# A change to a kernel

A Trainium2 kernel in Tile for eight cores. Each change is traced through the code before it is run; then its result is given, and at the end why.

## The inputs

From the reference program:

~~~python
kernel_name = 'mk_xattn_ffn_d1_seqx_r4_c7e211'
~~~

The reference program's inputs, by name, type and shape, before any split over the cores:

~~~text
x: bfloat16 [4, 512, 1024]
ctx_4096: bfloat16 [4, 64, 1024]
L0_xattn_Wq: bfloat16 [1536, 1024]
L0_xattn_Wk: bfloat16 [384, 1024]
L0_xattn_Wv: bfloat16 [384, 1024]
L0_xattn_Wo: bfloat16 [1024, 1536]
L0_ffn_w_gate: bfloat16 [2752, 1024]
L0_ffn_w_up: bfloat16 [2752, 1024]
L0_ffn_w_down: bfloat16 [1024, 2752]
~~~

## The kernel

This version passes the check below.

~~~python
from contextlib import ExitStack
from concourse import mybir, bass
from concourse.masks import make_identity
from concourse.libnrt import PhysicalAddress, get_dma_mask_from_physical, logical_to_physical_core_id
BF = mybir.dt.bfloat16
F32 = mybir.dt.float32
I8 = mybir.dt.int8
ALU = mybir.AluOpType
AF = mybir.ActivationFunctionType
X = mybir.AxisListType.X
POOL = mybir.EngineType.Pool
SCALE = 96.0 ** -0.5
GROUPS = [list(range(8))]
def input_shard_spec():
    eight = ("core_a", "core_b", "hbm")
    return {
        "x": (("core_a", "core_b"), None, None),
        "ctx_4096": (("core_a", "core_b"), None, None),
        "L0_xattn_Wq": ("hbm", None),
        "L0_xattn_Wk": ("hbm", None),
        "L0_xattn_Wv": ("hbm", None),
        "L0_xattn_Wo": (eight, None),
        "L0_ffn_w_gate": (eight, None),
        "L0_ffn_w_up": (eight, None),
        "L0_ffn_w_down": (eight, None),
    }
def kernel(tc, ins, outs):
    nc = tc.nc
    out = outs[0]
    x, ctx = ins["x"], ins["ctx_4096"]
    Wq, Wk, Wv, Wo = (ins["L0_xattn_" + n] for n in ("Wq", "Wk", "Wv", "Wo"))
    Wg, Wu, Wd = (ins["L0_ffn_w_" + n] for n in ("gate", "up", "down"))
    V, S, G, T = nc.vector, nc.scalar, nc.gpsimd, nc.tensor
    es = ExitStack()
    P0 = es.enter_context(tc.sbuf_pool(name="p0", bufs=1))
    idt = P0.tile([128, 128], BF, name="idt")
    make_identity(nc, idt[:])
    half = P0.tile([128, 1], F32, name="half")
    G.memset(half[:], -0.5)
    gu_all = [P0.tile([128, 8, 8, 344], BF, name="gu_all%d" % i) for i in range(2)]
    x1 = [P0.tile([128, 1024], F32, name="x1_%d" % c) for c in range(2)]
    xqT = [P0.tile([128, 8, 128], BF, name="xqT%d" % c) for c in range(2)]
    sx = [P0.tile([128, 1], F32, name="sx%d" % c) for c in range(2)]
    wsend = [P0.tile([128, 2752], BF, name="ws%d" % i) for i in range(2)]
    dsend = P0.tile([128, 22, 128], BF, name="dsend")
    def layernorm(pool, src, dst):
        st = pool.tile([128, 12], F32, name="bnst", bufs=3)
        mv = pool.tile([128, 4], F32, name="bnmv", bufs=3)
        V.bn_stats(st[:, 0:6], src[:, 0:512])
        V.bn_stats(st[:, 6:12], src[:, 512:1024])
        V.bn_aggr(mv[:, 0:2], st[:])
        V.tensor_scalar(mv[:, 2:3], mv[:, 1:2], 1e-5, None, ALU.add)
        G.tensor_tensor(mv[:, 3:4], mv[:, 2:3], half[:], ALU.pow)
        V.tensor_scalar(dst, src, mv[:, 0:1], mv[:, 3:4], ALU.subtract, ALU.mult)
    def absmax_scale(pool, am, s):
        n = s.shape[0]
        inv = pool.tile([128, 1], F32, name="inv", bufs=4)
        V.tensor_scalar(s, am, 1.0 / 127.0, 1e-8, ALU.mult, ALU.max)
        V.reciprocal(inv[0:n, :], s)
        return inv[0:n, :]
    def copy(eng, dst, src):
        if eng == "s":
            S.copy(dst, src)
        else:
            V.tensor_copy(dst, src)
    ae = ExitStack()
    A = ae.enter_context(tc.sbuf_pool(name="att", bufs=1))
    wo_all = A.tile([128, 8, 12, 128], BF, name="wo_all")
    aorecv = [A.tile([128, 1536], BF, name="aorecv%d" % c) for c in range(2)]
    wosend = A.tile([128, 12, 128], BF, name="wosend")
    qT = A.tile([128, 8, 512], BF, name="qT")
    kT = A.tile([128, 2, 576], BF, name="kT")
    v = A.tile([128, 4, 2, 96], BF, name="v")
    vc = A.tile([128, 2, 2, 96], BF, name="vc")
    xo = A.tile([128, 2, 1024], BF, name="xo")
    ee = ExitStack()
    E = ee.enter_context(tc.sbuf_pool(name="early", bufs=1, side="right"))
    PE1 = ee.enter_context(tc.psum_pool(name="ps1", bufs=1))
    pid = nc.sync.partition_id()
    G.memset(vc[:], 0.0)
    G.memset(dsend[:, 21, :], 0.0)
    scratch = gu_all[1][:].rearrange("p r k o -> p (r k o)")
    def slot(i):
        return scratch[:, i * 1024:(i + 1) * 1024]
    def load(a, *parts):
        for (r0, n, w, src) in parts:
            nc.sync.dma_start(out=a[r0:r0 + n, 0:w], in_=src)
        return a
    def bank():
        return PE1.tile([128, 512], F32, name="bk", bufs=8)
    def transpose_blocks(mk, src, rows, dst, ncol=8, evict="s"):
        t = mk()[:].bitcast(BF).rearrange("p (k r) -> p k r", k=8)
        for k in range(ncol):
            T.transpose(t[:, k, 0:rows], src[0:rows, k * 128:(k + 1) * 128], idt[0:rows, 0:rows])
        copy(evict, dst, t[:, 0:ncol, 0:rows])
    xnT = E.tile([128, 8, 640], BF, name="xnT")
    wkT = E.tile([128, 8, 192], BF, name="wkT")
    wvT = E.tile([128, 8, 192], BF, name="wvT")
    xt, wkv, wq = {}, {}, {}
    def load_x(t):
        xt[t] = load(slot(t), (0, 128, 1024, x[0, t * 128:(t + 1) * 128, :]))
    def load_kv(i, g):
        wkv[2 * i + g] = load(slot(5 + 2 * i + g), (0, 96, 1024, (Wk, Wv)[i][g * 96:(g + 1) * 96, :]))
    def load_q(i):
        g, j = i // 3, i % 3
        r0 = (4 * g + 3) * 96 + 32 * j
        wq[i] = load(slot(9 + i), (0, 96, 1024, Wq[(4 * g + j) * 96:(4 * g + j + 1) * 96, :]), (96, 32, 1024, Wq[r0:r0 + 32, :]))
    gu_nat = [[E.tile([128, 1024], BF, name="gun%d%d" % (wi, t)) for t in range(3)] for wi in range(2)]
    dn_nat = E.tile([128, 2752], BF, name="dn")
    wo_nat = scratch[:, 15360:16896]
    def load_gu(wi, t):
        load(gu_nat[wi][t], (0, 128 if t < 2 else 88, 1024, (Wg, Wu)[wi][t * 128:min(344, t * 128 + 128), :]))
    load_x(0)
    load_kv(0, 0)
    load_x(1)
    load_kv(0, 1)
    load_x(2)
    load_q(0)
    load_x(3)
    cx = load(slot(4), (0, 64, 1024, ctx[0]), (64, 64, 1024, ctx[0]))
    load_q(1)
    load_kv(1, 0)
    load_kv(1, 1)
    load_gu(0, 0)
    load_gu(0, 1)
    load_gu(0, 2)
    load_q(2)
    load_gu(1, 0)
    load_q(3)
    load_gu(1, 1)
    load_gu(1, 2)
    load_q(4)
    load_q(5)
    load(dn_nat, (0, 128, 2752, Wd[:, :]))
    load(wo_nat, (0, 128, 1536, Wo[:, :]))
    for c in range(2):
        nc.sync.dma_start(out=xo[:, c, :], in_=x[0, bass.ds((pid % 2) * 128 + c * 256, 128), :])
    def x_trans(t):
        transpose_blocks(bank, xt[t], 128, xnT[:, :, t * 128:(t + 1) * 128], evict="vs"[t % 2])
    def prep_kv(i, wT):
        for g in range(2):
            transpose_blocks(bank, wkv[2 * i + g], 96, wT[:, :, g * 96:(g + 1) * 96], evict="sv"[g])
    wqT = {}
    wq_store = [xqT[0][:], xqT[1][:], x1[0][:].bitcast(BF)[:, 0:1024].rearrange("p (k r) -> p k r", k=8),
                x1[1][:].bitcast(BF)[:, 0:1024].rearrange("p (k r) -> p k r", k=8)]
    def wq_trans(i):
        wqT[i] = wq_store[i % 4]
        transpose_blocks(bank, wq[i], 128, wqT[i], evict="s")
    def q_proj(i):
        g, j = i // 3, i % 3
        ps = bank()
        for k in range(8):
            T.matmul(ps[:], lhsT=wqT[i][:, k, :], rhs=xnT[:, k, 0:512], start=k == 0, stop=k == 7)
        S.activation(qT[0:96, 4 * g + j, :], ps[0:96, :], AF.Copy, scale=SCALE)
        V.tensor_scalar(qT[32 * j:32 * j + 32, 4 * g + 3, :], ps[96:128, :], SCALE, None, ALU.mult)
    psc = []
    def k_proj(g):
        if g == 0:
            psc.append(bank())
        ps = bank()
        lt = [wkT[:, k, g * 96:g * 96 + 96] for k in range(8)]
        for k in range(8):
            T.matmul(ps[0:96, :], lhsT=lt[k], rhs=xnT[:, k, 0:512], start=k == 0, stop=k == 7)
        for k in range(8):
            T.matmul(psc[0][0:96, g * 64:g * 64 + 64], lhsT=lt[k], rhs=xnT[:, k, 512:576], start=k == 0, stop=k == 7)
        V.tensor_copy(kT[0:96, g, 0:512], ps[0:96, :])
        if g == 1:
            V.tensor_copy(kT[0:96, :, 512:576], psc[0][0:96, 0:128].rearrange("p (g n) -> p g n", g=2))
    def v_proj(t):
        ps = bank()
        for k in range(8):
            T.matmul(ps[:, 0:192], lhsT=xnT[:, k, t * 128:(t + 1) * 128], rhs=wvT[:, k, :], start=k == 0, stop=k == 7)
        pv = ps[:, 0:192].rearrange("p (g d) -> p g d", g=2)
        if t < 4:
            S.copy(v[:, t, :, :], pv)
        else:
            S.copy(vc[0:64, 0, :, :], pv[0:64])
            S.copy(vc[64:128, 1, :, :], pv[64:128])
    def scales(a, rows, widths):
        am = E.tile([128, 4], F32, name="wam", bufs=4)
        for i, (t, w) in enumerate(zip(a, widths)):
            V.tensor_reduce(out=am[0:rows, i:i + 1], in_=t[0:rows, 0:w], axis=X, op=ALU.max, apply_absolute_value=True)
        if len(a) > 1:
            V.tensor_reduce(out=am[0:rows, 3:4], in_=am[0:rows, 0:len(a)], axis=X, op=ALU.max)
        m = am[0:rows, 3:4] if len(a) > 1 else am[0:rows, 0:1]
        s = am[0:rows, 3:4]
        return s, absmax_scale(E, m, s)
    def requant(a, rows, n, s, inv, eng):
        i8 = E.tile([128, 1024], I8, name="wi8", bufs=2)
        S.activation(i8[0:rows, 0:n], a[0:rows, 0:n], AF.Copy, scale=inv)
        dq = E.tile([128, 1024], BF, name="wdq", bufs=3)
        eng.tensor_scalar(dq[0:rows, 0:n], i8[0:rows, 0:n], s, None, ALU.mult)
        return dq
    dqs = {}
    def quant_gu(wi, t):
        rows = 128 if t < 2 else 88
        a = gu_nat[wi][t]
        s, inv = scales([a], rows, [1024])
        dqs[wi, t] = requant(a, rows, 1024, s, inv, (G, V)[wi])
    def trans_gu(wi, t):
        rows = 128 if t < 2 else 88
        snd = wsend[wi][:].rearrange("p (k r) -> p k r", k=8)
        transpose_blocks(bank, dqs[wi, t], rows, snd[:, :, t * 128:t * 128 + rows], evict="sv"[t % 2])
    def trans_wo():
        transpose_blocks(bank, wo_nat[:, 0:1024], 128, wosend[:, 0:8, :], evict="v")
        transpose_blocks(bank, wo_nat[:, 1024:1536], 128, wosend[:, 8:12, :], ncol=4)
    dn = [dn_nat[:, c0:c0 + w] for (c0, w) in ((0, 1024), (1024, 1024), (2048, 704))]
    dns = []
    def quant_dn(i):
        if i == 0:
            dns.extend(scales(dn, 128, (1024, 1024, 704)))
        w = dn[i].shape[1]
        dqs["d", i] = requant(dn[i], 128, w, dns[0], dns[1], V)
    def trans_dn(i):
        dq = dqs["d", i]
        t = bank()[:].bitcast(BF).rearrange("p (k r) -> p k r", k=8)
        nb = dn[i].shape[1] // 128
        for k in range(nb):
            T.transpose(t[:, k, :], dq[:, k * 128:(k + 1) * 128], idt[:])
        if i == 2:
            T.transpose(t[0:64, nb, :], dq[:, 640:704], idt[:])
        copy("sv"[i % 2], dsend[:, 8 * i:8 * i + nb, :], t[:, 0:nb, :])
        if i == 2:
            S.copy(dsend[0:64, 21, :], t[0:64, nb, :])
    with tc.manual_schedule(engines={mybir.EngineType.PE}):
        layernorm(E, xt[0], xt[0])
        prep_kv(0, wkT)
        layernorm(E, xt[1], xt[1])
        x_trans(0)
        wq_trans(0)
        x_trans(1)
        layernorm(E, xt[2], xt[2])
        transpose_blocks(bank, cx, 128, xnT[:, :, 512:640])
        wq_trans(1)
        layernorm(E, xt[3], xt[3])
        x_trans(2)
        prep_kv(1, wvT)
        x_trans(3)
        quant_gu(0, 0)
        k_proj(0)
        quant_gu(0, 1)
        wq_trans(2)
        k_proj(1)
        quant_gu(0, 2)
        q_proj(0)
        wq_trans(3)
        quant_gu(1, 0)
        v_proj(0)
        v_proj(1)
        q_proj(1)
        wq_trans(4)
        quant_gu(1, 1)
        v_proj(2)
        v_proj(3)
        trans_gu(0, 0)
        quant_gu(1, 2)
        q_proj(2)
        wq_trans(5)
        v_proj(4)
        trans_wo()
        trans_gu(0, 1)
        quant_dn(0)
        q_proj(3)
        trans_gu(0, 2)
        quant_dn(1)
        q_proj(4)
        trans_gu(1, 0)
        quant_dn(2)
        q_proj(5)
        cc_cm = tc.collective(
            replica_groups=GROUPS,
            shared_outs=[wo_all[:], gu_all[0][:], gu_all[1][:], aorecv[0][:], aorecv[1][:]], sems=5)
        cc = cc_cm.__enter__()
        i_wo = cc.remote_dma_broadcast_einops(
            wo_all[:].rearrange("p r k o -> p r (k o)"), wosend[:].rearrange("p k o -> p (k o)"),
            remote_sem=cc.sems[0], repeat="R p f -> S p R f")
        cc.wait_inc(cc.sems[0], i_wo, acquire=[wo_all[:]])
        def bcast_gu(wi):
            inc = cc.remote_dma_broadcast_einops(
                gu_all[wi][:].rearrange("p r k o -> p r (k o)"), wsend[wi][:],
                remote_sem=cc.sems[1 + wi], repeat="R p f -> S p R f")
            cc.wait_inc(cc.sems[1 + wi], inc, acquire=[gu_all[wi][:]])
        bcast_gu(0)
        trans_gu(1, 1)
        trans_gu(1, 2)
        bcast_gu(1)
        for i in range(3):
            trans_dn(i)
    ee.close()
    le = ExitStack()
    L = le.enter_context(tc.sbuf_pool(name="late", bufs=1, side="right", reuse_waits="tile"))
    PS = le.enter_context(tc.psum_pool(name="ps2", bufs=1, reuse_waits="tile"))
    aosend = [L.tile([128, 768], BF, name="aosend%d" % q) for q in range(4)]
    pairs = [(q, g, hp) for q in range(4) for g in range(2) for hp in range(2)]
    at, atT = {}, {}
    scs = [PS.tile([128, 1536], F32, name="sc%d" % i) for i in range(2)]
    mps = [PS.tile([128, 512], F32, name="mp%d" % i) for i in range(2)]
    sc = {i: scs[i % 2] for i in range(len(pairs))}
    mp = {i: mps[i % 2] for i in range(len(pairs))}
    mp_turn = [0]
    def mp_tile():
        mp_turn[0] ^= 1
        return mps[mp_turn[0]]
    nms, sums, rcs = {}, {}, {}
    def maxes(i, e):
        win = sc[i][:, 0:576] if e == 0 else sc[i][:, 960:1536]
        return V.tensor_reduce(out=nms[i][e][:], in_=win, axis=X, op=ALU.max, negate=True)
    def exps(i):
        a = at[i] = L.tile([128, 1152], BF, name="at", bufs=3)
        sums[i] = L.tile([128, 2, 1], F32, name="rsum", bufs=4)
        for e in range(2):
            win = sc[i][:, 0:576] if e == 0 else sc[i][:, 960:1536]
            S.activation(a[:, e * 576:(e + 1) * 576], win, AF.Exp, bias=nms[i][e][:], accum_out=sums[i][:, e, :])
    def scores(i):
        q, g, hp = pairs[i]
        ps = sc[i]
        nms[i] = [L.tile([128, 1], F32, name="nm%d" % e, bufs=4) for e in range(2)]
        lt = [qT[0:96, 4 * g + 2 * hp + e, q * 128:(q + 1) * 128] for e in range(2)]
        main = [kT[0:96, g, 0:512], kT[0:96, g, 512:576]]
        free = [T.matmul(ps[:, 0:512], lhsT=lt[0], rhs=main[0], start=True, stop=True),
                T.matmul(ps[:, 512:576], lhsT=lt[0], rhs=main[1], start=True, stop=True),
                T.matmul(ps[:, 960:1024], lhsT=lt[1], rhs=main[1], start=True, stop=True)]
        m0 = maxes(i, 0)
        last = T.matmul(ps[:, 1024:1536], lhsT=lt[1], rhs=main[0], start=True, stop=True)
        tc.declare_no_dep(last.ins, m0.ins, reason="m0 reads banks 0 and 1, the matmul writes bank 2")
        if i - 2 in evict1:
            for f in free:
                tc.declare_no_dep(f.ins, evict1[i - 2].ins, reason="the copy reads bank 2, the matmul writes banks 0 and 1")
    evict1 = {}
    def trans(i):
        a = at[i]
        m0 = mp[i][:].bitcast(BF)[:, 0:512].rearrange("p (b t) -> p b t", b=4)
        m1 = sc[i][:].bitcast(BF)[:, 2048:2688].rearrange("p (b t) -> p b t", b=5)
        o = atT[i] = L.tile([128, 9, 128], BF, name="atT", bufs=2)
        for b in range(9):
            T.transpose(m0[:, b, :] if b < 4 else m1[:, b - 4, :], a[:, b * 128:(b + 1) * 128], idt[:])
        evict1[i] = V.tensor_copy(o[:, 4:9, :], m1)
        rcs[i] = L.tile([128, 2, 1], F32, name="rc", bufs=4)
        V.reciprocal(rcs[i][:], sums[i][:])
        S.copy(o[:, 0:4, :], m0)
    def pvs(i):
        q, g, hp = pairs[i]
        p = mp[i][:, 256:448]
        for e in range(2):
            o = p[:, e * 96:(e + 1) * 96]
            for b in range(4):
                T.matmul(o, lhsT=atT[i][:, 5 * e + b, :], rhs=v[:, b, g, :], start=b == 0, stop=False)
            T.matmul(o, lhsT=atT[i][:, 4, :], rhs=vc[:, e, g, :], start=False, stop=True)
        hd = (4 * g + 2 * hp) * 96
        V.tensor_tensor(aosend[q][:, hd:hd + 192].rearrange("p (h d) -> p h d", h=2), p.rearrange("p (h d) -> p h d", h=2),
                        rcs[i][:].to_broadcast([128, 2, 96]), ALU.mult)
    def exchange(c):
        for arm in tc.SwitchCoreId([POOL], n=256):
            r = arm.logical % 8
            h = r % 2
            for tgt, par in ((r ^ 1, 1 - h), (r, h)):
                phys = logical_to_physical_core_id(arm.logical - r + tgt, arm.node_id_4, trn_type="TRN2")
                pa = PhysicalAddress.from_phys(phys, node_id=arm.node_id_4)
                cc.remote_dma(aorecv[c][:, 768 * h:768 * h + 768], aosend[2 * c + par][:], remote_sem=cc.sems[3 + c],
                              pid=pa.pnc, routing_id=pa.rid,
                              dma_engine_mask=get_dma_mask_from_physical(arm.pa.phys, phys))
        cc.wait_inc(cc.sems[3 + c], 32, acquire=[aorecv[c][:]])
    aoT = {}
    def ao_trans(c, stores):
        aoT[c] = L.tile([128, 12, 128], BF, name="aoT", bufs=2)
        for (c0, nb, mk, eng) in ((0, 8, stores[0], "v"), (8, 4, stores[1], "s")):
            transpose_blocks(lambda: mk[:, 0:512], aorecv[c][:, c0 * 128:(c0 + nb) * 128], 128, aoT[c][:, c0:c0 + nb, :], ncol=nb, evict=eng)
    def wo_half(c, hf):
        ps = scs[1 - hf]
        hs = slice(hf * 512, (hf + 1) * 512)
        for kk in range(12):
            T.matmul(ps[:, 0:512], lhsT=aoT[c][:, kk, :], rhs=wo_all[:, 4 * hf:4 * hf + 4, kk, :],
                     start=kk == 0, stop=kk == 11)
        V.tensor_tensor(x1[c][:, hs], ps[:, 0:512], xo[:, c, hs], ALU.add)
    xq = {}
    def ln2(c):
        xc = L.tile([128, 1024], F32, name="xc", bufs=2)
        layernorm(L, x1[c], xc[:])
        am = L.tile([128, 1], F32, name="xam", bufs=2)
        V.tensor_reduce(out=am[:], in_=xc[:], axis=X, op=ALU.max, apply_absolute_value=True)
        inv = absmax_scale(L, am[:], sx[c][:])
        i8 = L.tile([128, 1024], I8, name="xi8", bufs=1)
        S.activation(i8[:], xc[:], AF.Copy, scale=inv)
        xq[c] = wsend[c][:, 0:1024]
        V.tensor_copy(xq[c], i8[:])
    def xq_trans(c, mk):
        transpose_blocks(mk, xq[c], 128, xqT[c][:], evict="v")
    n = len(pairs)
    with tc.manual_schedule(engines={mybir.EngineType.PE, mybir.EngineType.DVE, mybir.EngineType.Activation}):
        scores(0)
        maxes(0, 1)
        exps(0)
        scores(1)
        for i in range(n + 1):
            if i + 1 < n:
                maxes(i + 1, 1)
                exps(i + 1)
            if i < n:
                trans(i)
            if i > 0:
                pvs(i - 1)
                if i % 8 == 0:
                    exchange(i // 8 - 1)
            if i + 2 < n:
                scores(i + 2)
            if i == n - 1:
                ao_trans(0, (scs[0], scs[0][:, 512:1024]))
        warm = L.tile([128, 1], F32, name="warm")
        S.activation(warm[:], half[:], AF.Silu)
        wo_half(0, 0)
        wo_half(0, 1)
        ao_trans(1, (mps[0], mps[1]))
        ln2(0)
        wo_half(1, 0)
        wo_half(1, 1)
        xq_trans(0, lambda: mps[0])
        ln2(1)
    cc_cm.__exit__(None, None, None)
    le.close()
    ae.close()
    F = es.enter_context(tc.sbuf_pool(name="ffn", bufs=1, reuse_waits="tile"))
    PF = es.enter_context(tc.psum_pool(name="ps3", bufs=1, reuse_waits="tile"))
    down_all = F.tile([128, 8, 22, 128], BF, name="down_all")
    with tc.collective(replica_groups=GROUPS, shared_outs=[down_all[:]], sems=1) as c2:
        inc = c2.remote_dma_broadcast_einops(
            down_all[:].rearrange("p r k o -> p r (k o)"), dsend[:].rearrange("p k o -> p (k o)"),
            remote_sem=c2.sems[0], repeat="R p f -> S p R f")
        c2.wait_inc(c2.sems[0], inc, acquire=[down_all[:]])
    hq = {}
    def mm_tile():
        return PF.tile([128, 512], F32, name="mm", bufs=2)
    def gate_up(c, extra=None):
        h = F.tile([128, 2752], F32, name="h", bufs=2)
        hm = F.tile([128, 8], F32, name="hm", bufs=2)
        for R in range(8):
            if R == 6 and extra:
                extra()
            ps = PF.tile([128, 1024], F32, name="gu", bufs=3)
            for wi in range(2):
                for k in range(8):
                    T.matmul(ps[:, wi * 512:wi * 512 + 344], lhsT=xqT[c][:, k, :], rhs=gu_all[wi][:, R, k, :],
                             start=k == 0, stop=k == 7)
            sil = F.tile([128, 344], F32, name="sil", bufs=2)
            S.activation(sil[:], ps[:, 0:344], AF.Silu, scale=sx[c][:])
            hs = h[:, R * 344:(R + 1) * 344]
            V.scalar_tensor_tensor(hs, ps[:, 512:856], sx[c][:], sil[:], ALU.mult, ALU.mult)
            V.tensor_reduce(out=hm[:, R:R + 1], in_=hs, axis=X, op=ALU.max, apply_absolute_value=True)
        am = F.tile([128, 1], F32, name="ham", bufs=2)
        sh = F.tile([128, 1], F32, name="sh", bufs=2)
        V.tensor_reduce(out=am[:], in_=hm[:], axis=X, op=ALU.max)
        inv = absmax_scale(F, am[:], sh[:])
        q = F.tile([128, 2816], BF, name="hq", bufs=1)
        G.memset(q[:, 2752:2816], 0.0)
        for (c0, w) in ((0, 1024), (1024, 1024), (2048, 704)):
            i8 = F.tile([128, 1024], I8, name="hi8", bufs=2)
            S.activation(i8[:, 0:w], h[:, c0:c0 + w], AF.Copy, scale=inv)
            V.tensor_copy(q[:, c0:c0 + w], i8[:, 0:w])
        hq[c] = (q, sh)
    hqTs = {}
    def hq_trans(c):
        q = hq[c][0]
        hqT = hqTs[c] = F.tile([128, 22, 128], BF, name="hqT", bufs=2)
        for i, (c0, nb) in enumerate(((0, 8), (8, 8), (16, 6))):
            transpose_blocks(mm_tile, q[:, c0 * 128:(c0 + nb) * 128], 128, hqT[:, c0:c0 + nb, :], ncol=nb, evict="vsv"[i])
    def down(c, w, done, extra=None):
        hqT, sh = hqTs[c], hq[c][1]
        y = F.tile([128, 1024], BF, name="y", bufs=2)
        for p in range(1024 // w):
            hs = slice(p * w, (p + 1) * w)
            ps = PF.tile([128, 512], F32, name="gu", bufs=3)
            for k in range(22):
                if extra and p == 1 and k == 14:
                    extra()
                T.matmul(ps[:, 0:w], lhsT=hqT[:, k, :], rhs=down_all[:, p * w // 128:(p + 1) * w // 128, k, :],
                         start=k == 0, stop=k == 21)
            V.scalar_tensor_tensor(y[:, hs], ps[:, 0:w], sh[:], x1[c][:, hs], ALU.mult, ALU.add)
            done(y, hs)
    with tc.manual_schedule(engines={mybir.EngineType.PE}):
        gate_up(0, lambda: xq_trans(1, mm_tile))
        gate_up(1, lambda: hq_trans(0))
    fin = gu_all[0][:].rearrange("p r k o -> p (r k o)")[:, 0:16384].rearrange("p (c r d) -> p c r d", c=2, r=8)
    with tc.collective(replica_groups=GROUPS, shared_outs=[fin], sems=6) as c3:
        def send(c, sem):
            def f(y, hs):
                sm = sem.pop(0)
                for arm in tc.SwitchCoreId([POOL], n=256):
                    r = arm.logical % 8
                    phys = logical_to_physical_core_id(arm.logical - r, arm.node_id_4, trn_type="TRN2")
                    pa = PhysicalAddress.from_phys(phys, node_id=arm.node_id_4)
                    full = get_dma_mask_from_physical(arm.pa.phys, phys)
                    bits = [e for e in range(16) if full >> e & 1][:8]
                    c3.remote_dma(fin[:, c, r, hs], y[:, hs], remote_sem=sm, pid=pa.pnc, routing_id=pa.rid,
                                  dma_engine_mask=sum(1 << e for e in bits))
                    if r == 0:
                        c3.wait_inc(sm, 64, acquire=[fin[:, c, :, hs]])
                for par in range(2):
                    dst = out.rearrange("b (t p) d -> p t b d", p=128)[:, 2 * c + par, :, hs]
                    eng = nc.scalar if par and c and hs.stop == 1024 else nc.sync
                    eng.dma_start(out=dst, in_=fin[:, c, par:8:2, hs])
            return f
        with tc.manual_schedule(engines={mybir.EngineType.PE}):
            down(0, 512, send(0, list(c3.sems[0:2])), lambda: hq_trans(1))
            down(1, 256, send(1, list(c3.sems[2:6])))
    es.close()
~~~

## The check

Each version is built for the chip and then run in the instruction-level simulator with its race detector on. The run must end, and the outputs must be finite and agree with the reference within bounds. A version can fail by a data race, a semaphore race, a deadlock, NaN or inf, wrong values, a read of memory that it has not written, or a refusal by the build. The simulator fills memory that was never written with NaN and refuses most reads of bytes that still belong to an earlier tile. Tile gives a tile its slot at its first write; tiles of one tag take their slots in the order in which the code first writes them, while other ready work may be reordered; a deadlock over slots is found when the kernel is built. The race detector takes semaphore waits and drains, with what follows from them, as order. Queue order serves between TensorE's matmuls and transposes, except in the row-tile case below; on another engine it does not order a compute instruction's write after an earlier compute instruction's read, whatever the distance. It also counts as data races, when nothing orders them, two engines on one PSUM bank and 32-partition quadrant, reads included; two matmuls from different row tiles of one tiling mode into one bank and quadrant; and two Pool instructions in which different Q7 cores both read or both write the same 16 partitions, the cores being counted from each operand's start partition. A wait on an engine's compute instruction covers its earlier compute instructions. Most reads of SBUF or PSUM bytes last written under another tensor's name are refused, padding included.

## Change 1, to the kernel above

~~~diff
--- before.py
+++ after.py
@@ -43,14 +43,16 @@
     sx = [P0.tile([128, 1], F32, name="sx%d" % c) for c in range(2)]
     wsend = [P0.tile([128, 2752], BF, name="ws%d" % i) for i in range(2)]
     dsend = P0.tile([128, 22, 128], BF, name="dsend")
-    def layernorm(pool, src, dst):
+    def ln_stats(pool, src):
         st = pool.tile([128, 12], F32, name="bnst", bufs=3)
-        mv = pool.tile([128, 4], F32, name="bnmv", bufs=3)
+        mv = pool.tile([128, 4], F32, name="bnmv", bufs=4)
         V.bn_stats(st[:, 0:6], src[:, 0:512])
         V.bn_stats(st[:, 6:12], src[:, 512:1024])
         V.bn_aggr(mv[:, 0:2], st[:])
-        V.tensor_scalar(mv[:, 2:3], mv[:, 1:2], 1e-5, None, ALU.add)
+        G.tensor_scalar(mv[:, 2:3], mv[:, 1:2], 1e-5, None, ALU.add)
         G.tensor_tensor(mv[:, 3:4], mv[:, 2:3], half[:], ALU.pow)
+        return mv
+    def ln_norm(mv, src, dst):
         V.tensor_scalar(dst, src, mv[:, 0:1], mv[:, 3:4], ALU.subtract, ALU.mult)
     def absmax_scale(pool, am, s):
         n = s.shape[0]
@@ -74,6 +76,8 @@
     vc = A.tile([128, 2, 2, 96], BF, name="vc")
     xo = A.tile([128, 2, 1024], BF, name="xo")
     ee = ExitStack()
+    e2 = ExitStack()
+    E2 = e2.enter_context(tc.sbuf_pool(name="early2", bufs=1, side="right"))
     E = ee.enter_context(tc.sbuf_pool(name="early", bufs=1, side="right"))
     PE1 = ee.enter_context(tc.psum_pool(name="ps1", bufs=1))
     pid = nc.sync.partition_id()
@@ -106,7 +110,7 @@
         r0 = (4 * g + 3) * 96 + 32 * j
         wq[i] = load(slot(9 + i), (0, 96, 1024, Wq[(4 * g + j) * 96:(4 * g + j + 1) * 96, :]), (96, 32, 1024, Wq[r0:r0 + 32, :]))
     gu_nat = [[E.tile([128, 1024], BF, name="gun%d%d" % (wi, t)) for t in range(3)] for wi in range(2)]
-    dn_nat = E.tile([128, 2752], BF, name="dn")
+    dn_nat = E2.tile([128, 2752], BF, name="dn")
     wo_nat = scratch[:, 15360:16896]
     def load_gu(wi, t):
         load(gu_nat[wi][t], (0, 128 if t < 2 else 88, 1024, (Wg, Wu)[wi][t * 128:min(344, t * 128 + 128), :]))
@@ -136,7 +140,7 @@
     for c in range(2):
         nc.sync.dma_start(out=xo[:, c, :], in_=x[0, bass.ds((pid % 2) * 128 + c * 256, 128), :])
     def x_trans(t):
-        transpose_blocks(bank, xt[t], 128, xnT[:, :, t * 128:(t + 1) * 128], evict="vs"[t % 2])
+        transpose_blocks(bank, xt[t], 128, xnT[:, :, t * 128:(t + 1) * 128], evict="svsv"[t])
     def prep_kv(i, wT):
         for g in range(2):
             transpose_blocks(bank, wkv[2 * i + g], 96, wT[:, :, g * 96:(g + 1) * 96], evict="sv"[g])
@@ -186,9 +190,9 @@
         s = am[0:rows, 3:4]
         return s, absmax_scale(E, m, s)
     def requant(a, rows, n, s, inv, eng):
-        i8 = E.tile([128, 1024], I8, name="wi8", bufs=2)
+        i8 = E2.tile([128, 1024], I8, name="wi8", bufs=2)
         S.activation(i8[0:rows, 0:n], a[0:rows, 0:n], AF.Copy, scale=inv)
-        dq = E.tile([128, 1024], BF, name="wdq", bufs=3)
+        dq = E2.tile([128, 1024], BF, name="wdq", bufs=3)
         eng.tensor_scalar(dq[0:rows, 0:n], i8[0:rows, 0:n], s, None, ALU.mult)
         return dq
     dqs = {}
@@ -213,7 +217,7 @@
         dqs["d", i] = requant(dn[i], 128, w, dns[0], dns[1], V)
     def trans_dn(i):
         dq = dqs["d", i]
-        t = bank()[:].bitcast(BF).rearrange("p (k r) -> p k r", k=8)
+        t = mps[i % 2][:].bitcast(BF).rearrange("p (k r) -> p k r", k=8)
         nb = dn[i].shape[1] // 128
         for k in range(nb):
             T.transpose(t[:, k, :], dq[:, k * 128:(k + 1) * 128], idt[:])
@@ -223,24 +227,29 @@
         if i == 2:
             S.copy(dsend[0:64, 21, :], t[0:64, nb, :])
     with tc.manual_schedule(engines={mybir.EngineType.PE}):
-        layernorm(E, xt[0], xt[0])
+        mv = [None] * 4
+        mv[0] = ln_stats(E, xt[0])
         prep_kv(0, wkT)
-        layernorm(E, xt[1], xt[1])
+        mv[1] = ln_stats(E, xt[1])
+        ln_norm(mv[0], xt[0], xt[0])
         x_trans(0)
         wq_trans(0)
+        mv[2] = ln_stats(E, xt[2])
+        ln_norm(mv[1], xt[1], xt[1])
         x_trans(1)
-        layernorm(E, xt[2], xt[2])
         transpose_blocks(bank, cx, 128, xnT[:, :, 512:640])
+        mv[3] = ln_stats(E, xt[3])
+        ln_norm(mv[2], xt[2], xt[2])
+        x_trans(2)
+        ln_norm(mv[3], xt[3], xt[3])
         wq_trans(1)
-        layernorm(E, xt[3], xt[3])
-        x_trans(2)
-        prep_kv(1, wvT)
         x_trans(3)
         quant_gu(0, 0)
         k_proj(0)
         quant_gu(0, 1)
+        prep_kv(1, wvT)
+        k_proj(1)
         wq_trans(2)
-        k_proj(1)
         quant_gu(0, 2)
         q_proj(0)
         wq_trans(3)
@@ -284,8 +293,6 @@
         trans_gu(1, 1)
         trans_gu(1, 2)
         bcast_gu(1)
-        for i in range(3):
-            trans_dn(i)
     ee.close()
     le = ExitStack()
     L = le.enter_context(tc.sbuf_pool(name="late", bufs=1, side="right", reuse_waits="tile"))
@@ -304,13 +311,17 @@
     nms, sums, rcs = {}, {}, {}
     def maxes(i, e):
         win = sc[i][:, 0:576] if e == 0 else sc[i][:, 960:1536]
-        return V.tensor_reduce(out=nms[i][e][:], in_=win, axis=X, op=ALU.max, negate=True)
+        r = V.tensor_reduce(out=nms[i][e][:], in_=win, axis=X, op=ALU.max, negate=True)
+        max1[i] = r
+        return r
     def exps(i):
         a = at[i] = L.tile([128, 1152], BF, name="at", bufs=3)
         sums[i] = L.tile([128, 2, 1], F32, name="rsum", bufs=4)
         for e in range(2):
             win = sc[i][:, 0:576] if e == 0 else sc[i][:, 960:1536]
-            S.activation(a[:, e * 576:(e + 1) * 576], win, AF.Exp, bias=nms[i][e][:], accum_out=sums[i][:, e, :])
+            x = S.activation(a[:, e * 576:(e + 1) * 576], win, AF.Exp, bias=nms[i][e][:], accum_out=sums[i][:, e, :])
+            if e == 0:
+                tc.declare_no_dep(x.ins, max1[i].ins, reason="both only read the scores")
     def scores(i):
         q, g, hp = pairs[i]
         ps = sc[i]
@@ -327,6 +338,7 @@
             for f in free:
                 tc.declare_no_dep(f.ins, evict1[i - 2].ins, reason="the copy reads bank 2, the matmul writes banks 0 and 1")
     evict1 = {}
+    max1 = {}
     def trans(i):
         a = at[i]
         m0 = mp[i][:].bitcast(BF)[:, 0:512].rearrange("p (b t) -> p b t", b=4)
@@ -366,7 +378,7 @@
         for (c0, nb, mk, eng) in ((0, 8, stores[0], "v"), (8, 4, stores[1], "s")):
             transpose_blocks(lambda: mk[:, 0:512], aorecv[c][:, c0 * 128:(c0 + nb) * 128], 128, aoT[c][:, c0:c0 + nb, :], ncol=nb, evict=eng)
     def wo_half(c, hf):
-        ps = scs[1 - hf]
+        ps = scs[hf]
         hs = slice(hf * 512, (hf + 1) * 512)
         for kk in range(12):
             T.matmul(ps[:, 0:512], lhsT=aoT[c][:, kk, :], rhs=wo_all[:, 4 * hf:4 * hf + 4, kk, :],
@@ -374,8 +386,8 @@
         V.tensor_tensor(x1[c][:, hs], ps[:, 0:512], xo[:, c, hs], ALU.add)
     xq = {}
     def ln2(c):
-        xc = L.tile([128, 1024], F32, name="xc", bufs=2)
-        layernorm(L, x1[c], xc[:])
+        xc = L.tile([128, 1024], F32, name="xc", bufs=1)
+        ln_norm(ln_stats(L, x1[c]), x1[c][:], xc[:])
         am = L.tile([128, 1], F32, name="xam", bufs=2)
         V.tensor_reduce(out=am[:], in_=xc[:], axis=X, op=ALU.max, apply_absolute_value=True)
         inv = absmax_scale(L, am[:], sx[c][:])
@@ -391,23 +403,26 @@
         maxes(0, 1)
         exps(0)
         scores(1)
-        for i in range(n + 1):
+        for i in range(3):
+            trans_dn(i)
+        for i in range(n):
             if i + 1 < n:
                 maxes(i + 1, 1)
                 exps(i + 1)
-            if i < n:
-                trans(i)
+            trans(i)
             if i > 0:
                 pvs(i - 1)
-                if i % 8 == 0:
-                    exchange(i // 8 - 1)
+                if i == 8:
+                    exchange(0)
             if i + 2 < n:
                 scores(i + 2)
-            if i == n - 1:
+            if i == n - 2:
                 ao_trans(0, (scs[0], scs[0][:, 512:1024]))
+        wo_half(0, 0)
+        pvs(n - 1)
+        exchange(1)
         warm = L.tile([128, 1], F32, name="warm")
         S.activation(warm[:], half[:], AF.Silu)
-        wo_half(0, 0)
         wo_half(0, 1)
         ao_trans(1, (mps[0], mps[1]))
         ln2(0)
@@ -417,6 +432,7 @@
         ln2(1)
     cc_cm.__exit__(None, None, None)
     le.close()
+    e2.close()
     ae.close()
     F = es.enter_context(tc.sbuf_pool(name="ffn", bufs=1, reuse_waits="tile"))
     PF = es.enter_context(tc.psum_pool(name="ps3", bufs=1, reuse_waits="tile"))
@@ -462,24 +478,26 @@
         hqT = hqTs[c] = F.tile([128, 22, 128], BF, name="hqT", bufs=2)
         for i, (c0, nb) in enumerate(((0, 8), (8, 8), (16, 6))):
             transpose_blocks(mm_tile, q[:, c0 * 128:(c0 + nb) * 128], 128, hqT[:, c0:c0 + nb, :], ncol=nb, evict="vsv"[i])
-    def down(c, w, done, extra=None):
+    def down(c, widths, done, extra=None):
         hqT, sh = hqTs[c], hq[c][1]
         y = F.tile([128, 1024], BF, name="y", bufs=2)
-        for p in range(1024 // w):
-            hs = slice(p * w, (p + 1) * w)
+        c0 = 0
+        for p, w in enumerate(widths):
+            hs = slice(c0, c0 + w)
             ps = PF.tile([128, 512], F32, name="gu", bufs=3)
             for k in range(22):
                 if extra and p == 1 and k == 14:
                     extra()
-                T.matmul(ps[:, 0:w], lhsT=hqT[:, k, :], rhs=down_all[:, p * w // 128:(p + 1) * w // 128, k, :],
+                T.matmul(ps[:, 0:w], lhsT=hqT[:, k, :], rhs=down_all[:, c0 // 128:(c0 + w) // 128, k, :],
                          start=k == 0, stop=k == 21)
             V.scalar_tensor_tensor(y[:, hs], ps[:, 0:w], sh[:], x1[c][:, hs], ALU.mult, ALU.add)
             done(y, hs)
+            c0 += w
     with tc.manual_schedule(engines={mybir.EngineType.PE}):
         gate_up(0, lambda: xq_trans(1, mm_tile))
         gate_up(1, lambda: hq_trans(0))
     fin = gu_all[0][:].rearrange("p r k o -> p (r k o)")[:, 0:16384].rearrange("p (c r d) -> p c r d", c=2, r=8)
-    with tc.collective(replica_groups=GROUPS, shared_outs=[fin], sems=6) as c3:
+    with tc.collective(replica_groups=GROUPS, shared_outs=[fin], sems=7) as c3:
         def send(c, sem):
             def f(y, hs):
                 sm = sem.pop(0)
@@ -499,6 +517,6 @@
                     eng.dma_start(out=dst, in_=fin[:, c, par:8:2, hs])
             return f
         with tc.manual_schedule(engines={mybir.EngineType.PE}):
-            down(0, 512, send(0, list(c3.sems[0:2])), lambda: hq_trans(1))
-            down(1, 256, send(1, list(c3.sems[2:6])))
+            down(0, (512, 512), send(0, list(c3.sems[0:2])), lambda: hq_trans(1))
+            down(1, (256, 256, 256, 128, 128), send(1, list(c3.sems[2:7])))
     es.close()
~~~

### Trace

1. The diff, in order.
 - `layernorm` splits into `ln_stats` and `ln_norm`; the epsilon add moves to Pool; tag `bnmv` goes from 3 to 4 slots.
 - New right-side pool `early2`, opened before `early`, holds `dn`, `wi8`, `wdq`; it closes after `late`.
 - `x_trans` eviction engines and the early PE order change.
 - `trans_dn` uses `mps[i % 2]` and runs after `scores(1)`.
 - `maxes` records `max1[i]`; `exps` declares no dependency between its e=0 activation and `max1[i]`.
 - `wo_half` uses `scs[hf]`; `xc` has 1 slot; the attention tail is reordered.
 - `down` takes a width list; `c3` has 7 semaphores.

2. Layernorm split. `G.tensor_scalar(mv[:, 2:3], mv[:, 1:2], ...)` has SBUF operands only, so the rule that GpSimd cannot reach PSUM is kept. Both Pool operations cover partitions 0-127, so each core reads its own 16 partitions, and Tile adds the wait for column 2. Four early statistics tiles fit four slots. `ln_norm(mv[0], ...)` reads columns 0 and 3, both written earlier. In `ln2`, `x1[c][:]` keeps its shape. Nothing fails here.

3. Early PE order. `k_proj(0)` needs `wkT` from `prep_kv(0, wkT)` and `xnT` columns 0-575. The four `x_trans` calls and the `cx` transpose all precede it. `prep_kv(1, wvT)` now comes after `k_proj(0)` but before `v_proj(0)`. `psc` stays live across two further `bank()` calls and one from `k_proj(1)`; with 8 banks its slot is not required back before its copy. Closed by that order.

4. Pools and space, in bytes per partition.
 - P0: 256 + 88064 + 8192 + 4096 + 11008 + 5632 = 117248, plus about 96 for `half` and `sx`.
 - A: 24576 + 6144 + 3072 + 8192 + 2304 + 1536 + 768 + 4096 = 50688.
 - `early2`: 5504 + 2048 + 6144 = 13696.
 - `late`: 6144 (`aosend`) + 6912 (`at`) + 4608 (`atT`) + 6144 (`aoT`) + 4096 (`xc`) + 1024 = 28928. Small tiles at 32-byte granules add rsum, nm0, nm1, rc 512, warm 32, bnst 192, bnmv 128, xam 64, inv 128, together 1056.
 - Total 211712, against about 208 KiB. It fits by about 1,100, thanks to the single `xc`. Closing order is `early`, `late`, `early2`, which is last-in first-out on the right side.

5. `trans_dn` late. Are `dqs["d", i]` alive? They are the last three `wdq` tiles of nine, in three slots; nothing takes those slots afterwards, and `early2` outlives the transposes. Their scale tiles in `early` are read only by instructions traced before `ee.close()`, the requant instructions among them. Tiles 0, 1, 2 use `mps[0]`, `mps[1]`, `mps[0]`; each use fits one 2 KiB bank, and Tile makes the next writer wait for the copy. For i=2, nb = 704 // 128 = 5, so block 21 gets its 64 rows. `dsend` is complete before `c2`. No fault.

6. The `exps` declaration. `scores(i)` calls `maxes(i, 0)`, which sets `max1[i]`; `maxes(i, 1)` then replaces it, before `exps(i)` runs in program order. So the declared partner is the DVE reduce over `sc[i][:, 960:1536]`. The activation at e=0 reads `sc[i][:, 0:576]`. Columns are fp32 and a bank holds 512 of them. Window 0 covers columns 0-511 in bank 0 and 512-575 in bank 1. Window 1 covers 960-1023 in bank 1 and 1024-1535 in bank 2. Both instructions therefore read bank 1 on all four quadrants, one on ScalarE and one on VectorE.

7. Is that allowed because "both only read the scores"? The Trainium skill's page on PSUM states that two engines on one bank and quadrant at once collide, ScalarE read with VectorE read included, even at disjoint columns. The check counts it as a data race as well.

8. Does another wait order the pair? Take i=0. DVE order is `maxes(0,0)`, `maxes(0,1)`. ACT's e=0 activation needs `nms[0][0]`, hence `maxes(0,0)` only. A wait on an instruction covers earlier ones, and `maxes(0,1)` is later. `maxes(0,1)` waits for the fourth score matmul and nothing on ACT's exp. The output slots `at` and `rsum` are fresh. Nothing orders the two.

9. A middle trip, i+1 = 8. DVE runs `maxes(8,0)` in `scores(8)` at the end of trip 6, then `maxes(8,1)` next. ACT runs its copy of trip 6, then exp e=0, which waits for `maxes(8,0)`. The `at` slot is that of pair 5, whose transposes are long past. PE work that might carry an order, `trans(8)`, follows both. For the last pair, 15, the picture is identical. The e=1 activation does wait on `maxes(i,1)` through its bias, but it comes after e=0. The suspicion holds on all 16 pairs. The dependency removed was the same-bank serialization that Tile would have given.

10. Tail. At i=14, `ao_trans(0)` writes `scs[0]` banks 0 and 1; `exps(14)` was issued at trip 13 and `trans(14)` uses bank 2. `wo_half(0,0)` uses `scs[0]` bank 0 and `wo_half(0,1)` uses `scs[1]` bank 0, after `exps(15)`. `pvs(15)` precedes `exchange(1)`, which reads `aosend[2]` and `aosend[3]`; `exchange(0)` at i=8 follows `pvs(7)`. `ln2(1)` takes the only `xc` slot after the readers of `ln2(0)`, which wait on nothing later. No cycle.

11. `down`. Widths sum to 1024 in both calls; slices of `down_all` start at 0, 2, 4, 6, 7 in units of 128 for c=1. Five semaphores, `c3.sems[2:7]`, serve five sends, each waited to 64 alone. The last slice stops at 1024. This closes.

12. Weighing. Space is the tightest place that closes. The one fault is step 6: the removed dependency leaves a ScalarE read and a VectorE read of PSUM bank 1 unordered, first at pair 0. No schedule supplies an ordering wait, and nothing earlier stops the build. A PSUM bank conflict is the forecast.

Verdict before the run: it fails with a data race (chance of passing: 4 in 100).

### Result

The version failed with a data race.

~~~text
concourse.bass_interp.WorkerRaceCondition: Worker process crashed during simulation: 1 (exit code 1), 2 (exit code 1), 3 (exit code 1), 4 (exit code 1), 5 (exit code 1), 6 (exit code 1), 7 (exit code 1), 8 (exit code 1)
Worker 1 raised bass_rust.PsumBankConflict: PSUM bank conflict (core 0): Activation READ(sc0_693) and the earlier DVE READ(sc0_693) both use PSUM bank 1, partitions 0-31, and nothing orders them: the earlier instruction is DVE instruction #64 and engine Activation is only synchronized with DVE instructions through #63. Two engines may not access one 2048-byte PSUM bank within the same 32-partition quadrant at the same time, reads included and whether or not their bytes overlap (here partitions 0-127 on DVE and 0-127 on Activation): the bank is one single-ported RAM per partition and the hardwa [cut]
Prior Instruction I-706 : DVE TensorReduce wait:S[PE_88]>=304 out=[dt.float32@nm1_700_set:[[1, 128], [1, 1]]] in=[dt.float32@sc0_693_set+960:[[1536, 128], [1, 576]]] op=AluOpType.max axis=AxisListType.X negate=True  update:S[DVE_88]++1 layer=timed_kernel
Current Instruction I-709 : ACT Activation wait:S[PE_88]>=304 out=[dt.bfloat16@at_707_set:[[1152, 128], [1, 576]], dt.float32@rsum_708_set:[[2, 128], [1, 1]]] in=[dt.float32@sc0_693_set:[[1536, 128], [1, 576]], dt.float32@nm0_699_set:[[1, 128], [1, 1]], 1, 0] func=ActivationFunctionType.Exp  update:S[Activation_88]++1 layer=timed_kernel
Prior Instruction Traceback:
File "kernel.py", line 403, in kernel
maxes(0, 1)
File "kernel.py", line 314, in maxes
r = V.tensor_reduce(out=nms[i][e][:], in_=win
~~~

## Trying a fix

Steps 6 to 8 found this: I-706, DVE instruction #64, is `maxes(0, 1)`, and I-709 is the e=0 `Exp`, synchronized with DVE only through #63. Deleting the `declare_no_dep` in `exps` restores Tile's wait; each 576-column window needs bank 1, so both reads must stay ordered.

~~~diff
--- before.py
+++ after.py
@@ -321,6 +321,4 @@
             win = sc[i][:, 0:576] if e == 0 else sc[i][:, 960:1536]
             x = S.activation(a[:, e * 576:(e + 1) * 576], win, AF.Exp, bias=nms[i][e][:], accum_out=sums[i][:, e, :])
-            if e == 0:
-                tc.declare_no_dep(x.ins, max1[i].ins, reason="both only read the scores")
     def scores(i):
         q, g, hp = pairs[i]
~~~

Without the declaration Tile orders each e=0 `Exp` after `maxes(i, 1)` on all 16 pairs, as the passing kernel did. That reduce never waits for its own pair's `Exp`, so no cycle arises. Tiles and space are unchanged, with about 1,100 bytes left. The two remaining declarations touch disjoint banks. The reordered tail, late `trans_dn` and five sends could still hide a fault, but their recount holds, so a pass is likely. Chance of passing: 88 in 100.

The patched version passed the check.

The patched version passed the check, so ordering the two reads removed the conflict; it was not run on a chip. The patch cures the fault by giving back the same-bank edge that Tile adds. It gives up what the declaration was meant to allow, the e=0 `Exp` beside `maxes(i, 1)`, and leaves `x` and `max1` unused. The other two declarations keep to disjoint banks, so neither needs mending.

## Why change 1 failed

The rule that decides the case is in the Trainium skill's page on PSUM and in the check: ScalarE and VectorE need an order on one bank and quadrant even when both only read. Before the change Tile's same-bank edge supplied it. A chip would be harmed when both reads are in bank 1 at the same time: that page measured such reads colliding, with an error and mostly wrong data.

The trace in hindsight. Step 6 decided it, by resolving `max1[i]` to the e=1 reduce and placing both windows in bank 1, and step 8 by finding no other wait. The failing run stopped at pair 0; the patched version ran on through the later pairs, the tail and the sends, and the check reported no second fault there.

To carry over. When a change declares no dependency between PSUM accesses on two of TensorE, ScalarE and VectorE, work out the banks of both windows, and which instruction the recorded name holds by then; two reads of one bank and quadrant still need an order.
